# A change to a kernel

A Trainium2 kernel in Tile. Each change is traced through the code before it is run; then its result is given, and at the end why.

## The inputs

From the reference program:

~~~python
kernel_name = 'mk_gps_d1_gnn_r16_1fc262'
~~~

The reference program's inputs, by name, type and shape:

~~~text
x: float32 [3125, 256]
src: int32 [100000]
dst: int32 [100000]
L0_gnn_theta_w: float32 [256, 256]
L0_gnn_theta_b: float32 [256]
L0_gnn_phi_w: float32 [256, 256]
L0_gnn_phi_b: float32 [256]
L0_mix_w_qkv: float32 [1536, 256]
L0_mix_w_out: float32 [256, 512]
L0_mix_b_out: float32 [256]
L0_ffn_Wr: float32 [256, 8]
L0_ffn_br: float32 [8]
L0_ffn_ln_g: float32 [8, 256]
L0_ffn_ln_b: float32 [8, 256]
L0_ffn_W1: float32 [8, 256, 1024]
L0_ffn_b1: float32 [8, 1024]
L0_ffn_W2: float32 [8, 1024, 256]
L0_ffn_b2: float32 [8, 256]
~~~

## The kernel

This version passes the check below. Parts that the changes do not touch are left out, as marked.

~~~python
from contextlib import ExitStack
import concourse.bass as bass
import concourse.tile as tile
from concourse import mybir
from concourse._compat import with_exitstack
from concourse.masks import make_identity
F32 = mybir.dt.float32
BF16 = mybir.dt.bfloat16
I32 = mybir.dt.int32
I16 = mybir.dt.int16
U32 = mybir.dt.uint32
AF = mybir.ActivationFunctionType
OP = mybir.AluOpType
AX = mybir.AxisListType
PSUM = bass.MemoryType.PSUM
DRAM = bass.MemoryType.DRAM
P = 128
N = 3125
NT = 25
NP = NT * P
TAIL = N - (NT - 1) * P
D = 256
NE = 100000
T = 782
EP = P * T
HEADS, DH = 8, 64
INNER = HEADS * DH
E = 8
H = 1024
FC = H // P
SM = 4 + FC
EPS = 1e-5
NEG = -1.0e38
GROUPS = ((12, 25), (6, 12), (1, 6), (0, 1))
STEPS = (240, 161, 228, 153)
CAPS = (512, 256, 256)
G = len(GROUPS)
COL = [sum(STEPS[:g]) for g in range(G + 1)]
# ... lines 39 to 45 stand in the diff
KR = EP // KEYS
# ... lines 47 to 53 stand in the diff
    clock = {"now": 0.0, "edges": 0, "tasks": 0, "pe": 0.0}
    def on_pe(us):
        clock["pe"] = max(clock["pe"], clock["now"]) + us / TICK
    def row_index(ap):
        return bass.IndirectOffsetOnAxis(ap=ap, axis=0)
    issued = []
    ahead = []
# ... lines 61 to 67 left out
    def gather(to, table, index):
        got = nc.gpsimd.indirect_dma_start(out=to, out_offset=None, in_=table, in_offset=row_index(index))
        behind([got])
    def scatter(*rows):
        put = []
        for table, index, of in rows:
# ... lines 74 to 78 left out
    s_d = dram.tile([EP + 1, D], F32, name="s_d")
    c_d = dram.tile([NP + P, D], F32, name="c_d")
    xs_d = [dram.tile([E * cap + 2 * P * (GROUPS[g][1] - GROUPS[g][0]), D], F32, name=f"xs_d{g}")
            for g, cap in enumerate(CAPS)]
    ys_d = [dram.tile([E * cap + 1, D], F32, name=f"ys_d{g}") for g, cap in enumerate(CAPS)]
    ident = keep.tile([P, P], F32, name="ident")
    make_identity(nc, ident)
    win = ExitStack()
    wide = win.enter_context(tc.tile_pool(name="win", bufs=WN))
    mm = win.enter_context(tc.tile_pool(name="mm", bufs=2, space=PSUM))
    early = ExitStack()
    ea = early.enter_context(tc.tile_pool(name="early", bufs=1))
    apart = ea.tile([P, P], I32, name="apart")
# ... lines 92 to 101 stand in the diff
    nc.vector.tensor_scalar(wraps_b, apart, float(1 - P), None, op0=OP.is_equal)
    ones = keep.tile([P, P], F32, name="ones")
    nc.vector.memset(ones, 1.0)
    count = keep.tile([P, E], F32, name="count")
    nc.gpsimd.iota(count, pattern=[[1, E]], base=0, channel_multiplier=0, allow_small_or_imprecise_dtypes=True)
    one_h = keep.tile([P, 1], BF16, name="one_h")
    nc.vector.memset(one_h, 1.0)
    node = keep.tile([P, NT], F32, name="node")
    nc.gpsimd.iota(node, pattern=[[P, NT]], base=0, channel_multiplier=1, allow_small_or_imprecise_dtypes=True)
    lane = node[:, 0:1]
    eps = keep.tile([P, 1], F32, name="eps")
    nc.vector.memset(eps, EPS)
    real = keep.tile([P, 1], F32, name="real")
    nc.vector.tensor_scalar(real, lane, float(TAIL), None, op0=OP.is_lt)
    dstI = ea.tile([P, T], I32, name="dstI")
# ... lines 117 to 127 stand in the diff
    br_sb = keep.tile([1, E], F32, name="br_sb")
    b2_sb = keep.tile([E, D], F32, name="b2_sb")
    sm = keep.tile([P, SM, E], F32, name="sm")
    bad = keep.tile([P, G], F32, name="bad")
    share = keep.tile([P, 2, NT], F32, name="share")
    slot_i = keep.tile([P, 2, NT], I32, name="slot_i")
    from_i = keep.tile([P, 2, NT], I32, name="from_i")
    full = keep.tile([P, E], F32, name="full")
# ... lines 136 to 141 left out
        for i0 in range(0, NT - 1, 6):
# ... lines 143 to 150 left out
    def normalize(to, of, mean, rs):
        nc.vector.tensor_scalar(to, of, mean, rs, op0=OP.subtract, op1=OP.mult)
    def norm_stages(work, ps, i, wb=None, b_rows=None, held=None):
        mean, var = moments(work, x_sb[:, i, :], 0)
        rs = work.tile([P, 1], F32, name="rs")
        nc.scalar.activation(rs, var, AF.Sqrt, bias=eps)
        yield
        nc.vector.reciprocal(rs, rs)
        xn = work.tile([P, D], F32, name="xn")
        normalize(xn, x_sb[:, i, :], mean, rs)
        tr = ps.tile([P, 2, P], F32, name="tr")
# ... lines 162 to 173 stand in the diff
            nc.scalar.copy(held["bt"][:, i % 5, :], bp)
            if i % 5 == 4:
                nc.sync.dma_start(b_rows[:, i - 4:i + 1, :], held["bt"])
    def skewed(pieces, stages, also):
        pieces = list(pieces)
        for k in range(len(pieces) + max(ago for _, ago in stages)):
            for stage, ago in stages:
# ... lines 181 to 184 left out
    def search(pool, work, ps, flat):
        table = flat.rearrange("(r t) -> r t", t=KEYS)
# ... lines 187 to 193 left out
        nc.gpsimd.iota(row, pattern=[[1, NP]], base=0, channel_multiplier=0)
# ... lines 195 to 200 left out
        run = pool.tile([P, NT], F32, name="run")
        nc.vector.tensor_reduce(run, past_p, AX.X, OP.add)
        keys = {}
        def fetch():
            run_i = pool.tile([P, NT], I32, name="run_i")
            nc.vector.tensor_copy(run_i, run)
            for i in reversed(range(NT)):
# ... lines 208 to 214 stand in the diff
            hit = pool.tile([P, KEYS], BF16, name="hit", bufs=2)
            nc.vector.tensor_scalar(hit, keys[i], node[:, i:i + 1], 0.0, op0=OP.is_ge, op1=OP.add,
                                    accum_out=upto[:, i:i + 1])
# ... lines 218 to 232 stand in the diff
            nc.vector.tensor_copy(fl[:, 0, g:g + 1], firsts[g])
            nc.vector.tensor_copy(fl[:, 1, g:g + 1], lasts[g])
# ... lines 235 to 242 stand in the diff
        nc.vector.tensor_scalar(to, to, ok, None, op0=OP.mult)
        valid = pool.tile([P, n], F32, name="valid")
        nc.vector.tensor_scalar(valid, fl[:, 1, 0:n], 0.0, None, op0=OP.is_ge)
        nc.vector.tensor_tensor(to, to, valid, OP.mult)
        dump = pool.tile([P, 1], F32, name="dump")
        nc.vector.tensor_scalar(dump, lane, float(DUMP), None, op0=OP.add)
        nc.vector.tensor_scalar(valid, fl[:, 1, 0:n], dump, None, op0=OP.subtract)
        nc.vector.tensor_tensor(to, to, valid, OP.mult)
        nc.vector.tensor_scalar(carry_i[:, 0:n], to, dump, None, op0=OP.add)
        new = pool.tile([P, P], F32, name="new")
        rows = pool.tile([P, 2, P], F32, name="rows")
        for g in range(n):
            rows_p = ps.tile([P, 2, P], F32, name="mm")
            for k in range(2):
                nc.tensor.transpose(rows_p[:, k, :], fl[:, k, g:g + 1].to_broadcast([P, P]), ident)
            yield 2
            if g == 0:
                nc.vector.memset(new[:, 0:1], 1.0)
            else:
                nc.vector.tensor_tensor(new[:, 0:1], rows_p[:, 0, 0:1], rows[:, 1, P - 1:P], OP.not_equal)
            rows = pool.tile([P, 2, P], F32, name="rows")
            nc.vector.tensor_copy(rows, rows_p)
            nc.vector.tensor_tensor(new[:, 1:P], rows[:, 0, 1:P], rows[:, 1, 0:P - 1], OP.not_equal)
            nc.vector.tensor_tensor(through[:, g, :], rows[:, 0, :], rows[:, 1, :], OP.not_equal)
            nc.vector.tensor_tensor(through[:, g, :], through[:, g, :], new, OP.add)
            nc.vector.tensor_scalar(through[:, g, :], through[:, g, :], NEG, None, op0=OP.mult)
# ... lines 269 to 275 left out
    def carry(pool, ps, g, last, chain):
        lt_p = ps.tile([P, 2, P], F32, name="mm")
        for c in range(2):
            nc.tensor.transpose(lt_p[:, c, :], last[:, c * P:(c + 1) * P], ident)
        on_pe(0.7)
        yield 3
        st = pool.tile([P, 2, P], F32, name="ct", bufs=2)
        for c in range(2):
            nc.vector.tensor_tensor_scan(st[:, c, :], through[:, g, :], lt_p[:, c, :],
                                         chain[0][:, c, P - 1:P] if chain else 0.0, op0=OP.add, op1=OP.max)
        chain[:] = [st]
        yield 2
        cr_p = ps.tile([P, D], F32, name="mm")
        for c in range(2):
            nc.tensor.transpose(cr_p[:, c * P:(c + 1) * P], st[:, c, :], ident)
        on_pe(0.7)
        yield 3
        cr = pool.tile([P, D], F32, name="cr", bufs=1)
# ... lines 294 to 310 stand in the diff
        give = work.tile([P, 2 * D], F32, name="give")
        nc.scalar.copy(give, am)
        yield 5
        nc.vector.tensor_max(r1, r1, r2)
        nc.vector.tensor_add(r1, r1, give[:, 0:D])
        yield 1
        nc.vector.scalar_tensor_tensor(xi, r1, 0.0, give[:, D:2 * D], op0=OP.max, op1=OP.add)
        yield 1
        mean, var = moments(work, xi, 1)
        rs = work.tile([P, 2], F32, name="rs1")
        nc.vector.tensor_scalar(rs[:, 0:1], var, EPS, None, op0=OP.add)
        nc.vector.reciprocal(rs[:, 1:2], rs[:, 0:1])
        nc.vector.tensor_scalar(rs[:, 1:2], rs[:, 1:2], var, EPS, op0=OP.mult, op1=OP.add)
# ... lines 324 to 332 stand in the diff
            nc.tensor.transpose(tr[:, c, :], xt[:, c * P:(c + 1) * P], ident)
        on_pe(0.6)
        yield 3
        xtT = work.tile([P, 2, P], F32, name="xtT")
        nc.scalar.copy(xtT, tr)
        yield 2
        lg = ps.tile([P, E], F32, name="mm")
        nc.tensor.matmul(lg, ones[0:1, :], br_sb, start=True, stop=False)
        for c in range(2):
# ... lines 342 to 351 stand in the diff
        nc.vector.tensor_sub(s1, top[:, :, 1], top[:, :, 0])
        nc.scalar.activation(s1, s1, AF.Exp)
        yield 4
        nc.vector.tensor_scalar(s0, s1, 1.0, None, op0=OP.add)
        nc.vector.reciprocal(s0, s0)
        nc.vector.tensor_mul(s1, s1, s0)
        which = ro.tile([P, nt, 2], F32, name="which")
        nc.vector.tensor_copy(which, top_i[:, :, 0:2])
        yield 1
        pick = ro.tile([P, 2, nt, E], F32, name="pick")
# ... lines 362 to 365 left out
    def slots(ro, ps, g, pick):
        (i0, i1), cap = GROUPS[g], CAPS[g]
        nt = i1 - i0
# ... lines 369 to 372 left out
        cnt_p = ps.tile([P, 2, nt, E], F32, name="mm")
# ... lines 374 to 378 left out
        upto = ro.tile([P, E, nt], F32, name="upto_e")
# ... lines 380 to 386 left out
        nc.vector.tensor_scalar(over, rank, float(cap), None, op0=OP.is_ge)
# ... lines 388 to 391 left out
        base = ro.tile([P, E], F32, name="base")
        nc.vector.tensor_scalar(base, count, float(cap), None, op0=OP.mult)
# ... lines 394 to 402 left out
        nc.vector.tensor_tensor(mine, pick, rank[:, None, :, :].to_broadcast([P, 2, nt, E]), OP.mult)
        slot_f = ro.tile([P, 2, nt], F32, name="slot_f")
        nc.vector.tensor_reduce(slot_f, mine, AX.X, OP.add)
        nc.vector.tensor_scalar(from_i[:, :, i0:i1], slot_f, float(E * cap), None, op0=OP.min)
        out2 = ro.tile([P, nt], F32, name="out2")
        nc.vector.tensor_scalar(out2, slot_f[:, 1, :], float(E * cap), float(nt * P), op0=OP.is_ge, op1=OP.mult)
        nc.vector.tensor_tensor(slot_f[:, 1, :], slot_f[:, 1, :], out2, OP.add)
# ... lines 410 to 434 stand in the diff
                    between[f]()
                yield
            self.second(FC)
            self.behind = [hT, w2t, done, {}]
        def second(self, f):
            if self.behind is None:
                return
            hT, w2t, done, yp = self.behind
            ns = self.n // P
            per = FC * ns // FC
            if f and f * per % FC == 0:
                done(f * per // FC - 1, yp[f * per // FC - 1])
            if f == FC:
                return
            for k in range(f * per, (f + 1) * per):
# ... lines 450 to 456 stand in the diff
            for f in range(FC + 1):
                self.second(f)
                yield
    def room(least=0.25):
        return max(least, clock["pe"] - clock["now"] - 2)
    class Stream:
        def __init__(self, wts, act, ps):
            self.wts, self.act, self.ps = wts, act, ps
            self.lots, self.through, self.open = [], set(), True
# ... lines 466 to 485 stand in the diff
                e = self.lots[u][1]
                xe = self.held["xe", u] = self.act.tile([P, 2, ROWS], F32, name="xe")
# ... lines 488 to 504 stand in the diff
                        yield room()
                    units.behind = None
                    if not self.open:
                        break
# ... lines 509 to 555 stand in the diff
                held["xe", e] = act.tile([P, 2, ROWS], F32, name="xe")
                for c in range(2):
                    nc.vector.tensor_scalar(held["xe", e][:, c, 0:P], xT[:, c, :], sm[:, c, e:e + 1],
                                            sm[:, 2 + c, e:e + 1], op0=OP.mult, op1=OP.add)
        scaled(0)
        o = act.tile([P, D], F32, name="o", bufs=1)
        def second_bias():
            bt_p = mm.tile([E, P], F32, name="mm")
            nc.tensor.transpose(bt_p, full, ident)
            bt = act.tile([E, P], F32, name="bt", bufs=1)
            nc.vector.tensor_copy(bt, bt_p)
            held["bt"] = bt
        def add_bias():
            bb = mm.tile([P, D], F32, name="mm")
            nc.tensor.matmul(bb, held["bt"], b2_sb, start=True, stop=True)
            nc.vector.tensor_add(o, x_sb[:, i, :], bb)
        units = Units(ps, act, P, True)
        for e in range(E):
            def done(r, yp, e=e):
                nc.vector.scalar_tensor_tensor(o, yp, full[:, e:e + 1], o, op0=OP.mult, op1=OP.add)
            between = {1: lambda e=e: scaled(e + 1)}
# ... lines 577 to 585 stand in the diff
        n = rows_in(i)
        nc.sync.dma_start(out[i * P:i * P + n, :], o[0:n])
    def all_of(steps):
        for _ in steps:
            pass
    ET = mybir.EngineType
# ... lines 592 to 594 left out
    work = first.enter_context(tc.tile_pool(name="first", bufs=3))
    once = first.enter_context(tc.tile_pool(name="once", bufs=1))
    ps1 = first.enter_context(tc.tile_pool(name="first_p", bufs=2, space=PSUM))
    ps0 = first.enter_context(tc.tile_pool(name="past_p", bufs=1, space=PSUM))
    wb = once.tile([P, 2, D], F32, name="wb")
    nc.scalar.dma_start(am_w[:, :, 0:D], thetaT.rearrange("(c p) o -> p c o", p=P))
    nc.scalar.dma_start(wb, phiT.rearrange("(c p) o -> p c o", p=P))
    run, keys, run_keys = search(ea, once, ps0, dst)
# ... lines 603 to 609 left out
    skewed((norm_stages(work, ps1, i, wb, b_rows, b_held) for i in range(NT)), ((4, 5), (3, 4), (2, 3), (1, 2), (0, 0)), {8: run_keys})
    first.close()
    ea = early.enter_context(tc.tile_pool(name="early2", bufs=1))
    wkv = ea.tile([P, 2, 2 * INNER], F32, name="wkv")
    nc.scalar.dma_start(wkv, wkvT.rearrange("(c p) e -> p c e", p=P))
    mixp = early.enter_context(tc.tile_pool(name="mix", bufs=2))
# ... lines 616 to 619 left out
    ok = ea.tile([P, 1], F32, name="ok")
# ... lines 621 to 648 left out
    def order():
# ... lines 650 to 652 left out
        fl = ea.tile([P, 2, G + 1], F32, name="fl")
# ... lines 654 to 658 left out
        prev_p = mm.tile([P, G], F32, name="mm")
# ... lines 660 to 673 left out
        nc.vector.tensor_reduce(rise, flag, AX.X, OP.add)
        nc.vector.tensor_add(bad[:, 0:1], bad[:, 0:1], rise)
        yield 1
        all_p = mm.tile([P, 1], F32, name="mm")
        nc.tensor.matmul(all_p, ones, bad[:, 0:1], start=True, stop=True)
        yield 2
        nc.vector.tensor_scalar(ok, all_p, 0.0, None, op0=OP.is_equal)
# ... lines 681 to 688 stand in the diff
        wkv_h = wkv.rearrange("p c (h e) -> p (c h) e", e=DH)
        nc.vector.tensor_reduce(wm, wkv_h, AX.X, OP.add)
        nc.vector.tensor_scalar(wm, wm, 1.0 / DH, None, op0=OP.mult)
        nc.vector.tensor_tensor(wkv_h, wkv_h, wm[:, :, None].to_broadcast([P, 4 * HEADS, DH]), OP.subtract)
    def mixer(i):
# ... lines 694 to 700 stand in the diff
        nc.scalar.activation(sq, kv.rearrange("p k (h e) -> p (k h) e", e=DH), AF.Square)
        vn = mixp.tile([P, INNER], F32, name="vn")
        nc.scalar.copy(vn, kv[:, 1, :])
        yield 3
        var = mixp.tile([P, 2 * HEADS], F32, name="var")
        nc.vector.tensor_reduce(var, sq, AX.X, OP.add)
        yield 2
        rs = mixp.tile([P, 2 * HEADS], F32, name="rsk")
        nc.scalar.activation(rs, var, AF.Sqrt, bias=eps, scale=1.0 / DH)
# ... lines 710 to 721 left out
    def mixer_product():
# ... lines 723 to 725 left out
        for s in range(2):
            half = slice(s * DH, (s + 1) * DH)
# ... lines 728 to 731 left out
            gp = mm.tile([P, D], F32, name="mm")
# ... lines 733 to 736 left out
            mp = mm.tile([P, D], F32, name="mm")
# ... lines 738 to 742 left out
    def start(task, at=None):
        clock["tasks"] += 1
        tasks.append([clock["now"] if at is None else at, clock["tasks"], task])
    def tick():
        while True:
# ... lines 748 to 750 left out
            one = min(due)
            before_it = len(issued)
            wait = next(one[2], None)
            if wait is None:
                tasks.remove(one)
            else:
                one[0] += wait
            clock["now"] += len(issued) - before_it
    late = ExitStack()
    at_hand = {}
# ... lines 761 to 767 stand in the diff
        at_hand["ffn"] = Stream(at_hand["wts"], at_hand["act"], at_hand["ffp"])
        start(at_hand["ffn"].go())
    class Both:
        def tile(self, shape, dt, name):
            return (at_hand["amp"] if name == "am" else mm).tile(shape, dt, name=name)
    both_ps = Both()
    def all_done(some):
        return not any(t[2] is one for t in tasks for one in some)
    def group(g):
        i0, i1 = GROUPS[g]
# ... lines 778 to 796 stand in the diff
        made = []
# ... lines 798 to 805 stand in the diff
        put = []
# ... lines 807 to 813 stand in the diff
        ffn.add(g)
# ... lines 815 to 844 stand in the diff
        return [(a, b - a) for a, b in zip(at, at[1:])]
    def folding():
        for g in range(G):
            last = None
            rows = s_d[1 + P * COL[g]:1 + P * COL[g + 1], :].rearrange("(p t) d -> p t d", t=STEPS[g])
            for w, (t0, n) in enumerate(starts(g)):
                for j in range(n):
                    while clock["edges"] < COL[g] + t0 + j + LAG and clock["edges"] < T + LAG:
                        yield 1
                    last = fold(wins[g, w], j, COL[g] + t0 + j, last)
# ... lines 855 to 886 left out
    sum_p = mm.tile([1, G], F32, name="mm")
# ... lines 888 to 897 left out
    with tc.If(wrong > 0), tc.tile_pool(name="general", bufs=1) as ge:
        flat_d = dram.tile([EP], I32, name="flat_d")
        dstI = ge.tile([P, T], I32, name="dstI")
        with tc.tile_pool(name="sort", bufs=1) as so, tc.tile_pool(name="sort_w", bufs=2) as sw, \
                tc.tile_pool(name="sort_p", bufs=1, space=PSUM) as ps:
            LOW = 64
# ... lines 904 to 917 left out
            for step in range(2):
# ... lines 919 to 935 left out
                base = sw.tile([P, LOW], F32, name="base")
# ... lines 937 to 945 left out
                    run_ = sw.tile([P, T], F32, name="run")
# ... lines 947 to 954 left out
            nc.vector.tensor_scalar(dstI, rec[:, :, 0], -1.0, float(N - 1), op0=OP.mult, op1=OP.add)
            nc.vector.tensor_copy(srcI, rec[:, :, 1])
            nc.sync.dma_start(flat_d.rearrange("(p t) -> p t", p=P), dstI)
        load_x()
        with tc.tile_pool(name="again", bufs=1) as ag, tc.tile_pool(name="again_w", bufs=2) as aw, \
                tc.tile_pool(name="again_mm", bufs=2, space=PSUM) as ps, \
# ... lines 961 to 970 stand in the diff
            nc.sync.dma_start(c_rows, low.to_broadcast([P, NT, D]))
            for i in range(NT):
                all_of(norm_stages(aw, ps1, i))
            rows = s_d[1:1 + EP, :].rearrange("(p t) d -> p t d", t=T)
            last = None
            for t0 in range(0, T, W):
                n = min(W, T - t0)
# ... lines 978 to 980 left out
                for j in range(n):
                    last = fold(g, j, t0 + j, last)
                nc.sync.dma_start(rows[:, t0:t0 + n, :], g[:, 0:n, :])
            all_of(carry(ag, ps, 0, last, []))
        with tc.tile_pool(name="all", bufs=2) as al, tc.tile_pool(name="all_w", bufs=2) as aw, \
                tc.tile_pool(name="all_p", bufs=2, space=PSUM) as ps, \
                tc.tile_pool(name="all_mm", bufs=1, space=PSUM) as pm:
# ... lines 988 to 1007 stand in the diff
    import numpy as np
    import concourse.bacc as bacc
    from concourse.bass_utils import run_bass_kernel_spmd
    a = np.asarray
    qkv = a(L0_mix_w_qkv)
    fill = np.zeros(EP - NE, np.int32)
    small = np.concatenate([a(L0_ffn_ln_g).reshape(E, 2, P), a(L0_ffn_ln_b).reshape(E, 2, P),
                            a(L0_ffn_b1).reshape(E, FC, P)], axis=1).transpose(2, 1, 0)
    arrays = {
# ... lines 1017 to 1019 left out
        "thetaT": a(L0_gnn_theta_w).T,
        "phiT": a(L0_gnn_phi_w).T,
        "gbias": np.concatenate([a(L0_gnn_theta_b), a(L0_gnn_phi_b)])[None],
        "wq": qkv[:INNER],
        "wkvT": qkv[INNER:].T,
        "woT": a(L0_mix_w_out).T,
        "bout": a(L0_mix_b_out)[None],
# ... lines 1027 to 1034 stand in the diff
    nc = bacc.Bacc("TRN2", target_bir_lowering=False, num_devices=1)
    args = [nc.dram_tensor(k, v.shape, mybir.dt.from_np(v.dtype), kind="ExternalInput").ap()
            for k, v in arrays.items()]
    args.append(nc.dram_tensor("out", (N, D), F32, kind="ExternalOutput").ap())
    with tile.TileContext(nc) as tc:
        gps_layer(tc, *args)
    return run_bass_kernel_spmd(nc, [arrays], core_ids=[0]).results[0]["out"]
~~~

## The check

Each version is built for the chip and then run in the instruction-level simulator with its race detector on. The run must end, and the outputs must be finite and agree with the reference within bounds. A version can fail by a data race, a semaphore race, a deadlock, NaN or inf, wrong values, a read of memory that it has not written, or a refusal by the build. The simulator fills memory that was never written with NaN and refuses most reads of bytes that still belong to an earlier tile. Tile gives a tile its slot at its first write; tiles of one tag take their slots in the order in which the code first writes them, while other ready work may be reordered; a deadlock over slots is found when the kernel is built. The race detector takes semaphore waits and drains, with what follows from them, as order. Queue order serves between TensorE's matmuls and transposes, except in the row-tile case below; on another engine it does not order a compute instruction's write after an earlier compute instruction's read, whatever the distance. It also counts as data races, when nothing orders them, two engines on one PSUM bank and 32-partition quadrant, reads included; two matmuls from different row tiles of one tiling mode into one bank and quadrant; and two Pool instructions in which different Q7 cores both read or both write the same 16 partitions, the cores being counted from each operand's start partition. A wait on an engine's compute instruction covers its earlier compute instructions. Most reads of SBUF or PSUM bytes last written under another tensor's name are refused, padding included.

## Change 1, to the kernel above

~~~diff
--- before.py
+++ after.py
@@ -39,7 +39,7 @@
 W = 8
 WN = 4
 LAG, CARRIED, PER_MIX = 6, 4, 8
-PER_TILE = (6, 5, 4, 6)
+PER_TILE = (4, 5, 4, 6)
 TICK = 1.25
 ROWS = 256
 KEYS = 391
@@ -47,7 +47,7 @@
 DUMP = NP
 @with_exitstack
 def gps_layer(ctx: ExitStack, tc: tile.TileContext, x, src, dst, thetaT, phiT, gbias, wq, wkvT,
-              woT, bout, wr, br, small, w1, w2, b2, out):
+              woT, bout, wr, br, small, w12, b2, out):
     nc = tc.nc
     keep = ctx.enter_context(tc.tile_pool(name="keep", bufs=1))
     dram = ctx.enter_context(tc.tile_pool(name="dram", bufs=1, space=DRAM))
@@ -92,10 +92,13 @@
     nc.gpsimd.iota(apart, pattern=[[1, P]], base=0, channel_multiplier=-1)
     before = keep.tile([P, P], F32, name="before")
     nc.vector.tensor_scalar(before, apart, 0.0, None, op0=OP.is_gt)
-    one_more = keep.tile([P, P], F32, name="one_more")
-    nc.vector.tensor_scalar(one_more, apart, -1.0, None, op0=OP.is_equal)
-    wraps = keep.tile([P, P], F32, name="wraps")
-    nc.vector.tensor_scalar(wraps, apart, float(P - 1), None, op0=OP.is_equal)
+    def to_next(pool, apart):
+        one_more = pool.tile([P, P], F32, name="one_more")
+        nc.vector.tensor_scalar(one_more, apart, -1.0, None, op0=OP.is_equal)
+        wraps = pool.tile([P, P], F32, name="wraps")
+        nc.vector.tensor_scalar(wraps, apart, float(P - 1), None, op0=OP.is_equal)
+        return one_more, wraps
+    following = to_next(ea, apart)
     one_less = ea.tile([P, P], F32, name="one_less")
     nc.vector.tensor_scalar(one_less, apart, 1.0, None, op0=OP.is_equal)
     wraps_b = ea.tile([P, P], F32, name="wraps_b")
@@ -117,11 +120,17 @@
     srcI = keep.tile([P, T], I32, name="srcI")
     cut = keep.tile([P, T], F32, name="cut")
     x_sb = keep.tile([P, NT, D], F32, name="x_sb")
-    xnT = keep.tile([P, NT, 2, P], F32, name="xnT")
-    xn2 = xnT.rearrange("p i c k -> p i (c k)")
+    SPLIT = GROUPS[0][0]
+    xn_lo = keep.tile([P, SPLIT, D], F32, name="xn_lo")
+    xn_hi = keep.tile([P, NT - SPLIT, D], F32, name="xn_hi")
+    def xn2(i):
+        return xn_lo[:, i, :] if i < SPLIT else xn_hi[:, i - SPLIT, :]
+    def xnT(i, c=None):
+        rows = xn2(i).rearrange("p (c k) -> p c k", c=2)
+        return rows if c is None else rows[:, c, :]
     end_i = keep.tile([P, NT], I32, name="end_i")
     carry_i = keep.tile([P, G], I32, name="carry_i")
-    through = keep.tile([P, G, P], F32, name="through")
+    through = keep.tile([P, G, P], BF16, name="through")
     am_w = keep.tile([P, 2, 2 * D], F32, name="am_w")
     bias = keep.tile([1, 2 * D], F32, name="bias")
     wr_sb = keep.tile([P, 2, E], F32, name="wr_sb")
@@ -162,12 +171,12 @@
         for c in range(2):
             nc.tensor.transpose(tr[:, c, :], xn[:, c * P:(c + 1) * P], ident)
         yield
-        nc.scalar.copy(xnT[:, i], tr)
+        nc.scalar.copy(xnT(i), tr)
         yield
         if wb is not None:
             bp = ps.tile([P, D], F32, name="bp")
             for c in range(2):
-                nc.tensor.matmul(bp, xnT[:, i, c, :], wb[:, c, :], start=(c == 0), stop=(c == 1))
+                nc.tensor.matmul(bp, xnT(i, c), wb[:, c, :], start=(c == 0), stop=(c == 1))
             yield
             if i % 5 == 0:
                 held["bt"] = work.tile([P, 5, D], F32, name="bt", bufs=2)
@@ -208,7 +217,7 @@
                 keys[i] = pool.tile([P, KEYS], I32, name=f"keys{i}")
                 gather(keys[i], table, run_i[:, i:i + 1])
         return run, keys, fetch
-    def places(pool, ps, run, keys, bound):
+    def places(pool, ps, run, keys, bound, following):
         upto = pool.tile([P, NT + 1], F32, name="upto")
         nc.vector.memset(upto[:, NT:NT + 1], 0.0)
         for i in reversed(range(NT)):
@@ -218,15 +227,15 @@
             yield 2
         nc.vector.scalar_tensor_tensor(upto[:, 0:NT], run, float(KEYS), upto[:, 0:NT], op0=OP.mult, op1=OP.add)
         next_p = ps.tile([P, NT], F32, name="mm")
-        nc.tensor.matmul(next_p, one_more, upto[:, 0:NT], start=True, stop=False)
-        nc.tensor.matmul(next_p, wraps, upto[:, 1:NT + 1], start=False, stop=True)
+        nc.tensor.matmul(next_p, following[0], upto[:, 0:NT], start=True, stop=False)
+        nc.tensor.matmul(next_p, following[1], upto[:, 1:NT + 1], start=False, stop=True)
         yield 2
         has = pool.tile([P, NT], F32, name="has")
         nc.vector.tensor_tensor(has, upto[:, 0:NT], next_p, OP.is_gt)
         nc.vector.tensor_tensor(has, has, upto[:, 0:NT], OP.mult)
         for (i0, i1), most in bound:
             nc.vector.tensor_scalar(end_i[:, i0:i1], has[:, i0:i1], float(most), None, op0=OP.min)
-    def borders(pool, ps, firsts, lasts, ok):
+    def borders(pool, ps, firsts, lasts, ok, following):
         n = len(firsts)
         fl = pool.tile([P, 2, n + 1], F32, name="fl")
         for g in range(n):
@@ -235,8 +244,8 @@
         nc.vector.memset(fl[:, 1, n:n + 1], -2.0)
         yield 1
         next_p = ps.tile([P, n], F32, name="mm")
-        nc.tensor.matmul(next_p, one_more, fl[:, 1, 0:n], start=True, stop=False)
-        nc.tensor.matmul(next_p, wraps, fl[:, 1, 1:n + 1], start=False, stop=True)
+        nc.tensor.matmul(next_p, following[0], fl[:, 1, 0:n], start=True, stop=False)
+        nc.tensor.matmul(next_p, following[1], fl[:, 1, 1:n + 1], start=False, stop=True)
         yield 2
         to = pool.tile([P, n], F32, name="to")
         nc.vector.tensor_tensor(to, fl[:, 1, 0:n], next_p, OP.not_equal)
@@ -294,17 +303,21 @@
         nc.vector.tensor_copy(cr, cr_p)
         yield 3
         scatter((c_d[:], carry_i[:, g:g + 1], cr))
-    def token_tile(work, ps, i, table, top, top_i):
-        xi = x_sb[:, i, :]
+    def last_rows(work, i, table):
         r1 = work.tile([P, D], F32, name="r1", bufs=4)
         gather(r1, table, end_i[:, i:i + 1])
-        r2 = work.tile([P, D], F32, name="r2", bufs=4)
-        nc.sync.dma_start(r2, c_d[i * P:(i + 1) * P, :])
+        return r1
+    def carried_rows(work, i, n):
+        r2 = work.tile([P, 3, D], F32, name="r2")
+        nc.sync.dma_start(r2[:, 0:n, :], c_d[i * P:(i + n) * P, :].rearrange("(i p) d -> p i d", p=P))
+        return r2
+    def token_tile(work, ps, i, r1, r2, top, top_i):
+        xi = x_sb[:, i, :]
         yield 2
         am = ps.tile([P, 2 * D], F32, name="am")
         nc.tensor.matmul(am, ones[0:1, :], bias, start=True, stop=False)
         for c in range(2):
-            nc.tensor.matmul(am, xnT[:, i, c, :], am_w[:, c, :], start=False, stop=False)
+            nc.tensor.matmul(am, xnT(i, c), am_w[:, c, :], start=False, stop=False)
         nc.tensor.matmul(am[:, D:2 * D], ident, xi, start=False, stop=True)
         on_pe(3.1)
         yield 3
@@ -324,9 +337,11 @@
         nc.scalar.activation(rs, rs, AF.Sqrt)
         yield 4
         nc.vector.reciprocal(rs, rs)
+        off = work.tile([P, 1], F32, name="off")
+        nc.vector.scalar_tensor_tensor(off, mean, -1.0, rs[:, 0:1], op0=OP.mult, op1=OP.mult)
         xt = work.tile([P, D], F32, name="xt")
-        normalize(xt, xi, mean, rs[:, 0:1])
-        nc.scalar.activation(xn2[:, i, :], xt, AF.Copy, scale=rs[:, 1:2])
+        nc.scalar.activation(xt, xi, AF.Identity, bias=off, scale=rs[:, 0:1])
+        nc.scalar.activation(xn2(i), xt, AF.Copy, scale=rs[:, 1:2])
         yield 3
         tr = ps.tile([P, 2, P], F32, name="mm")
         for c in range(2):
@@ -342,10 +357,8 @@
             nc.tensor.matmul(lg, xtT[:, c, :], wr_sb[:, c, :], start=False, stop=(c == 1))
         on_pe(0.5)
         yield 6
-        logit = work.tile([P, E], F32, name="logit")
-        nc.vector.tensor_copy(logit, lg)
-        nc.vector.max(top, logit)
-        nc.vector.max_index(top_i, top, logit)
+        nc.vector.max(top, lg)
+        nc.vector.max_index(top_i, top, lg)
     def shares(ro, i0, i1, top, top_i, made):
         nt = i1 - i0
         s0, s1 = share[:, 0, i0:i1], share[:, 1, i0:i1]
@@ -410,25 +423,27 @@
         nc.vector.tensor_copy(slot_i[:, :, i0:i1], slot_f)
     def rows_in(i):
         return P if i < NT - 1 else TAIL
-    def load_w1(pool, e, queue, name="w1t"):
-        w1t = pool.tile([P, 2, FC, P], F32, name=name)
-        queue.dma_start(w1t, w1[e])
-        return w1t
-    def load_w2(pool, e, queue, name="w2t"):
-        w2t = pool.tile([P, FC, D], F32, name=name)
-        queue.dma_start(w2t, w2[e])
-        return w2t
+    HALF = FC * D
+    def first_of(w):
+        return w.rearrange("p (c f k) -> p c f k", c=2, f=FC)
+    def second_of(w):
+        return w.rearrange("p (f d) -> p f d", f=FC)
+    def load_w(pool, e, queue):
+        w = pool.tile([P, 2 * HALF], F32, name="w")
+        queue.dma_start(w, w12[e])
+        return first_of(w[:, 0:HALF]), second_of(w[:, HALF:2 * HALF])
     class Units:
         def __init__(self, ps, act, n, whole=False):
             self.ps, self.act, self.n, self.behind, self.whole = ps, act, n, None, whole
         def run(self, e, w1t, xe, w2t, done, between):
             n = self.n
-            hT = self.act.tile([P, FC, ROWS], F32, name="hT")
+            hT = []
             for f in range(FC):
                 hp = self.ps.tile([P, ROWS], F32, name="hp")
                 for c in range(2):
                     nc.tensor.matmul(hp[:, 0:n], w1t[:, c, f, :], xe[:, c, 0:n], start=(c == 0), stop=(c == 1))
-                nc.scalar.activation(hT[:, f, 0:n], hp[:, 0:n], AF.Gelu, bias=sm[:, 4 + f, e:e + 1])
+                hT.append(self.act.tile([P, ROWS], F32, name="hT", bufs=14))
+                nc.scalar.activation(hT[f][:, 0:n], hp[:, 0:n], AF.Gelu, bias=sm[:, 4 + f, e:e + 1])
                 on_pe(n / P * 0.46)
                 self.second(f)
                 if f in between:
@@ -450,7 +465,7 @@
                 r, q = k // FC, k % FC
                 if q == 0:
                     yp[r] = self.ps.tile([P, D], F32, name="yp")
-                nc.tensor.matmul(yp[r], hT[:, q, r * P:(r + 1) * P], w2t[:, q, :], start=(q == 0),
+                nc.tensor.matmul(yp[r], hT[q][:, r * P:(r + 1) * P], w2t[:, q, :], start=(q == 0),
                                  stop=(q == FC - 1 and self.whole))
             on_pe(per * 0.46)
         def last(self):
@@ -466,20 +481,26 @@
             self.held = {}
         def add(self, g):
             self.lots += [(g, e, h) for e in range(E) for h in range(CAPS[g] // ROWS)]
-        def of(self, what, g, e, h):
-            n = CAPS[g] // ROWS
-            return what[g][0:E * CAPS[g]].rearrange("(e p h s) d -> e h p s d", p=P, h=n, s=ROWS // P)[e, h]
-        def rows(self, u):
-            if u < len(self.lots) and ("xs", u) not in self.held:
-                xs = self.held["xs", u] = self.act.tile([P, ROWS // P, D], F32, name="xs", bufs=4)
-                nc.scalar.dma_start(xs, self.of(xs_d, *self.lots[u]))
+        def two(self, what, v):
+            g, e, h = self.lots[2 * v]
+            one = CAPS[g] == 2 * ROWS
+            rows = what[g][e * CAPS[g]:e * CAPS[g] + 2 * ROWS]
+            return rows.rearrange("(k p s) d -> p k s d", p=P, k=1 if one else 2)
+        def at(self, to):
+            return xn_hi[:, 4 * to:4 * to + 4, :]
+        def as_two(self, rows, v):
+            return rows.rearrange("p (k s) d -> p k s d", k=1 if CAPS[self.lots[2 * v][0]] == 2 * ROWS else 2)
+        def rows(self, v):
+            if 2 * v < len(self.lots) and ("xs", v) not in self.held:
+                xs = self.held["xs", v] = self.at(v % 2)
+                nc.scalar.dma_start(self.as_two(xs, v), self.two(xs_d, v))
         def turn(self, u):
-            if ("xs", u) in self.held and ("tr", u) not in self.held:
+            if ("xs", u // 2) in self.held and ("tr", u) not in self.held:
                 tr = self.held["tr", u] = self.ps.tile([P, 2, ROWS], F32, name="trf", bufs=1)
                 for c in range(2):
                     for r in range(ROWS // P):
                         nc.tensor.transpose(tr[:, c, r * P:(r + 1) * P],
-                                            self.held["xs", u][:, r, c * P:(c + 1) * P], ident)
+                                            self.held["xs", u // 2][:, u % 2 * 2 + r, c * P:(c + 1) * P], ident)
                 on_pe(ROWS / P * 0.6)
         def scaled(self, u):
             if ("tr", u) in self.held and ("xe", u) not in self.held:
@@ -488,17 +509,13 @@
                 for c in range(2):
                     nc.scalar.activation(xe[:, c, :], self.held["tr", u][:, c, :], AF.Identity,
                                          bias=sm[:, 2 + c, e:e + 1], scale=sm[:, c, e:e + 1])
-        def next_w1(self, q):
-            self.held["w1", q] = load_w1(self.wts, q % E, nc.scalar)
-        def next_w2(self, q):
-            self.held["w2", q] = load_w2(self.wts, q % E, nc.scalar)
+        def next_w(self, q):
+            self.held["w", q] = load_w(self.wts, q % E, nc.scalar)
         def go(self):
             units = Units(self.ps, self.act, ROWS)
-            ns = ROWS // P
             u, q = 0, -1
-            self.next_w1(0)
-            self.next_w1(1)
-            self.next_w2(0)
+            for k in range(3):
+                self.next_w(k)
             while True:
                 if u == len(self.lots):
                     for _ in units.last():
@@ -509,47 +526,49 @@
                     while u == len(self.lots):
                         yield 1
                 if ("xe", u) not in self.held:
-                    for k in range(3):
-                        self.rows(u + k)
+                    self.rows(u // 2)
                     yield 8
                     self.turn(u)
                     yield 2
                     self.scaled(u)
                     yield 2
                 g, e, h = self.lots[u]
-                ys = self.act.tile([P, ns, D], F32, name="ys")
+                v = u // 2
+                if u % 2 == 0:
+                    ys = self.at(2) if v % 2 else self.act.tile([P, 4, D], F32, name="ys", bufs=1)
                 def done(r, yp, u=u, ys=ys):
                     g, e, h = self.lots[u]
                     nc.tensor.matmul(yp, ident[0:E, e:e + 1].to_broadcast([E, P]), b2_sb, start=False, stop=True)
-                    nc.scalar.copy(ys[:, r, :], yp)
-                    if r == ns - 1:
-                        nc.scalar.dma_start(self.of(ys_d, g, e, h), ys)
+                    nc.scalar.copy(ys[:, u % 2 * 2 + r, :], yp)
+                    if u % 2 and r:
+                        nc.scalar.dma_start(self.two(ys_d, u // 2), self.as_two(ys, u // 2))
                         if u + 1 == len(self.lots) or self.lots[u + 1][0] != g:
                             self.through.add(g)
-                between = {1: lambda: self.rows(u + 3), 4: lambda: self.turn(u + 1), 6: lambda: self.scaled(u + 1)}
+                between = {4: lambda: self.turn(u + 1), 6: lambda: self.scaled(u + 1)}
+                if u % 2 == 0:
+                    between[1] = lambda: self.rows(v + 1)
                 if h == 0:
                     q += 1
                     if q:
-                        between[0] = lambda: self.next_w1(q + 1)
-                    between[7] = lambda: self.next_w2(q + 1)
-                for _ in units.run(e, self.held["w1", q], self.held["xe", u], self.held["w2", q], done, between):
+                        between[7] = lambda: self.next_w(q + 2)
+                w1t, w2t = self.held["w", q]
+                for _ in units.run(e, w1t, self.held["xe", u], w2t, done, between):
                     yield room()
                 u += 1
-            self.next_w1(q + 2)
-            self.next_w2(q + 2)
-            for e in range(2):
-                for what in ("w1", "w2"):
-                    dense_held[what, e] = self.held[what, q + 1 + e]
-    def dense_tile(act, ps, mm, i, pick, held, next_w1, next_w2, ahead_of):
+            self.next_w(q + 3)
+            for e in range(3):
+                dense_w[e] = self.held["w", q + 1 + e]
+    def dense_tile(act, ps, mm, i, pick, w, next_w):
         by = act.tile([P, 2, E], F32, name="by", bufs=1)
         for k in range(2):
             nc.vector.tensor_scalar(by[:, k, :], pick[:, k, 0, :], share[:, k, i:i + 1], None, op0=OP.mult)
         nc.vector.tensor_add(full, by[:, 0, :], by[:, 1, :])
         tr = mm.tile([P, 2, P], F32, name="mm")
         for c in range(2):
-            nc.tensor.transpose(tr[:, c, :], xn2[:, i, c * P:(c + 1) * P], ident)
+            nc.tensor.transpose(tr[:, c, :], xn2(i)[:, c * P:(c + 1) * P], ident)
         xT = act.tile([P, 2, P], F32, name="xT", bufs=1)
         nc.vector.tensor_copy(xT, tr)
+        held = {}
         yield 1
         def scaled(e):
             if e < E:
@@ -577,9 +596,8 @@
             if e == 0:
                 between.update({2: second_bias, 4: add_bias})
             if e:
-                between[0] = lambda e=e: next_w1(e - 1 + ahead_of)
-                between[7] = lambda e=e: next_w2(e - 1 + ahead_of)
-            for _ in units.run(e, held["w1", e], held["xe", e], held["w2", e], done, between):
+                between[7] = lambda e=e: next_w(e - 1)
+            for _ in units.run(e, w[e][0], held["xe", e], w[e][1], done, between):
                 yield 1
         for _ in units.last():
             yield 1
@@ -681,8 +699,8 @@
         yield 1
         firsts = [dstI[:, COL[g]:COL[g] + 1] for g in range(G)]
         lasts = [dstI[:, COL[g + 1] - 1:COL[g + 1]] for g in range(G)]
-        yield from borders(ea, mm, firsts, lasts, ok)
-        yield from places(ea, mm, run, keys, [(GROUPS[g], P * COL[g + 1]) for g in range(G)])
+        yield from borders(ea, mm, firsts, lasts, ok, following)
+        yield from places(ea, mm, run, keys, [(GROUPS[g], P * COL[g + 1]) for g in range(G)], following)
     dots_p = p1.tile([P, 4, P], F32, name="dots_p")
     def mixer_weights():
         wm = ea.tile([P, 2 * 2 * HEADS], F32, name="wm")
@@ -694,7 +712,7 @@
         kv = p2.tile([P, 2, INNER], F32, name="kv")
         for k in range(2):
             for c in range(2):
-                nc.tensor.matmul(kv[:, k, :], xnT[:, i, c, :], wkv[:, c, k * INNER:(k + 1) * INNER],
+                nc.tensor.matmul(kv[:, k, :], xnT(i, c), wkv[:, c, k * INNER:(k + 1) * INNER],
                                  start=(c == 0), stop=(c == 1))
         yield 6
         sq = mixp.tile([P, 2 * HEADS, DH], F32, name="sq")
@@ -761,7 +779,7 @@
     chain = []
     def open_late():
         early.close()
-        for name, n in (("tok", 2), ("route", 1), ("wts", 2), ("act", 2), ("end", 4)):
+        for name, n in (("tok", 2), ("route", 1), ("wts", 3), ("act", 2), ("end", 2)):
             at_hand[name] = late.enter_context(tc.tile_pool(name=name, bufs=n))
         at_hand["ffp"] = late.enter_context(tc.tile_pool(name="ffp", bufs=2, space=PSUM))
         at_hand["amp"] = late.enter_context(tc.tile_pool(name="amp", bufs=1, space=PSUM))
@@ -778,19 +796,27 @@
         ro = at_hand["route"]
         top = ro.tile([P, i1 - i0, E], F32, name="top")
         top_i = ro.tile([P, i1 - i0, E], U32, name="top_i")
+        tok = at_hand["tok"]
+        table = s_d[0:1 + P * COL[g + 1], :]
+        r1 = {}
         if g == G - 1:
-            for e in (2, 3):
-                dense_w1(e)
-                dense_w2(e)
-        yield from carry(at_hand["tok"], mm, g, clock["last"], chain)
+            r1[i0] = last_rows(tok, i0, table)
+            for e in (3, 4):
+                into_windows(e)
+        yield from carry(tok, mm, g, clock["last"], chain)
         yield CARRIED
         mine = []
         for i in range(i0, i1):
-            one = token_tile(at_hand["tok"], both_ps, i, s_d[0:1 + P * COL[g + 1], :], top[:, i - i0, :],
-                             top_i[:, i - i0, :])
+            if (i - i0) % 3 == 0:
+                r2 = carried_rows(tok, i, min(3, i1 - i))
+            if i not in r1:
+                r1[i] = last_rows(tok, i, table)
+            one = token_tile(tok, both_ps, i, r1[i], r2[:, (i - i0) % 3, :], top[:, i - i0, :], top_i[:, i - i0, :])
             mine.append(one)
             start(one)
             yield PER_TILE[g]
+        if g == G - 1:
+            start(combines(1))
         while not all_done(mine):
             yield 1
         yield 1
@@ -798,8 +824,8 @@
         yield from shares(ro, i0, i1, top, top_i, made)
         yield 1
         if g == G - 1:
-            yield from dense_tile(at_hand["act"], at_hand["ffp"], mm, 0, made[0], dense_held, dense_w1,
-                                  dense_w2, 4)
+            clock["dense"] = True
+            yield from dense_tile(at_hand["act"], at_hand["ffp"], mm, 0, made[0], dense_w, next_dense)
             return
         yield from slots(ro, mm, g, made[0])
         yield 6
@@ -807,7 +833,7 @@
         for i in range(i0, i1):
             n = rows_in(i)
             for k in range(2):
-                put.append((xs_d[g][:], slot_i[0:n, k, i:i + 1], xn2[0:n, i, :]))
+                put.append((xs_d[g][:], slot_i[0:n, k, i:i + 1], xn2(i)[0:n]))
         scatter(*put)
         yield 6
         ffn = at_hand["ffn"]
@@ -815,30 +841,48 @@
         ffn.open = g < G - 2
         while g not in ffn.through:
             yield 1
-        yield 24
-        for i in range(i0, i1):
-            start(combine(g, i))
-            yield 4
-    dense_held = {}
-    def dense_w1(e):
-        if e < E:
-            dense_held["w1", e] = (load_w1(wide, e, nc.sync, "g") if e // 2 % 2 else
-                                         load_w1(at_hand["wts"], e, nc.sync))
-    def dense_w2(e):
-        if e < E:
-            dense_held["w2", e] = (load_w2(wide, e, nc.sync, "g") if e // 2 % 2 else
-                                         load_w2(at_hand["wts"], e, nc.sync))
-    def combine(g, i):
+        if g == 0:
+            yield 24
+            yield from combines(g)
+        elif g == G - 2:
+            while "dense" not in clock:
+                yield 1
+            yield 20
+            yield from combines(g)
+    dense_w = {}
+    def into_windows(e):
+        halves = []
+        for k in range(2):
+            half = wide.tile([P, HALF], F32, name="g")
+            nc.sync.dma_start(half, w12[e, :, k * HALF:(k + 1) * HALF])
+            halves.append(half)
+        dense_w[e] = first_of(halves[0]), second_of(halves[1])
+    def next_dense(e):
+        if e < 3:
+            dense_w[e + 5] = load_w(at_hand["wts"], e + 5, nc.sync)
+    def combine(g, i, nt):
         n = rows_in(i)
-        y = [at_hand["end"].tile([P, D], F32, name=f"y{k}") for k in range(2)]
-        for k in range(2):
-            gather(y[k][0:n], ys_d[g][:], from_i[0:n, k, i:i + 1])
+        y = [at_hand["end"].tile([P, 2, D], F32, name=f"y{k}") for k in range(2)]
+        for t in range(nt):
+            for k in range(2):
+                gather(y[k][0:n, t, :], ys_d[g][:], from_i[0:n, k, i + t:i + t + 1])
+            yield 1
         yield 6
-        nc.vector.scalar_tensor_tensor(y[0][0:n], y[0][0:n], share[0:n, 0, i:i + 1], x_sb[0:n, i, :],
-                                       op0=OP.mult, op1=OP.add)
-        nc.vector.scalar_tensor_tensor(y[1][0:n], y[1][0:n], share[0:n, 1, i:i + 1], y[0][0:n],
-                                       op0=OP.mult, op1=OP.add)
-        nc.sync.dma_start(out[i * P:i * P + n, :], y[1][0:n])
+        for t in range(nt):
+            for k, also in enumerate((x_sb[0:n, i + t, :], y[0][0:n, t, :])):
+                nc.vector.scalar_tensor_tensor(y[k][0:n, t, :], y[k][0:n, t, :], share[0:n, k, i + t:i + t + 1], also,
+                                               op0=OP.mult, op1=OP.add)
+            yield 1
+        rows = out[i * P:i * P + n] if nt == 1 else out[i * P:(i + nt) * P].rearrange("(t p) d -> p t d", p=P)
+        nc.sync.dma_start(rows, y[1][0:n, 0, :] if nt == 1 else y[1])
+    def combines(g):
+        i0, i1 = GROUPS[g]
+        whole = i1 - (i1 == NT)
+        for i in range(i0, whole, 2):
+            start(combine(g, i, min(2, whole - i)))
+            yield 8
+        if i1 == NT:
+            start(combine(g, NT - 1, 1))
     def starts(g):
         n = -(-STEPS[g] // W)
         at = [STEPS[g] * k // n for k in range(n + 1)]
@@ -961,10 +1005,13 @@
                 tc.tile_pool(name="again_p", bufs=1, space=PSUM) as ps1:
             run, keys, run_keys = search(ag, ag, ps1, flat_d)
             run_keys()
-            all_of(places(ag, ps, run, keys, [((0, NT), EP)]))
+            apart = ag.tile([P, P], I32, name="apart")
+            nc.gpsimd.iota(apart, pattern=[[1, P]], base=0, channel_multiplier=-1)
+            following = to_next(ag, apart)
+            all_of(places(ag, ps, run, keys, [((0, NT), EP)], following))
             yes = ag.tile([P, 1], F32, name="yes")
             nc.vector.memset(yes, 1.0)
-            all_of(borders(ag, ps, [dstI[:, 0:1]], [dstI[:, T - 1:T]], yes))
+            all_of(borders(ag, ps, [dstI[:, 0:1]], [dstI[:, T - 1:T]], yes, following))
             cuts(dstI, 0, T)
             low = ag.tile([P, 1, D], F32, name="low")
             nc.vector.memset(low, NEG)
@@ -988,20 +1035,17 @@
             for i in range(NT):
                 top = al.tile([P, 1, E], F32, name="top")
                 top_i = al.tile([P, 1, E], U32, name="top_i")
-                all_of(token_tile(al, pm, i, s_d[:], top[:, 0, :], top_i[:, 0, :]))
+                all_of(token_tile(al, pm, i, last_rows(al, i, s_d[:]), carried_rows(al, i, 1)[:, 0, :], top[:, 0, :],
+                                  top_i[:, 0, :]))
                 made = []
                 all_of(shares(al, i, i + 1, top, top_i, made))
-                held = {}
-                def next_w1(e):
-                    if e < E:
-                        held["w1", e] = load_w1(aw, e, nc.sync)
-                def next_w2(e):
-                    if e < E:
-                        held["w2", e] = load_w2(aw, e, nc.sync)
-                for e in range(2):
-                    next_w1(e)
-                    next_w2(e)
-                all_of(dense_tile(al, ps, pm, i, made[0], held, next_w1, next_w2, 2))
+                w = {}
+                def next_w(e):
+                    if e + 2 < E:
+                        w[e + 2] = load_w(aw, e + 2, nc.sync)
+                for e in range(-2, 0):
+                    next_w(e)
+                all_of(dense_tile(al, ps, pm, i, made[0], w, next_w))
 def kernel(x, src, dst, L0_gnn_theta_w, L0_gnn_theta_b, L0_gnn_phi_w, L0_gnn_phi_b, L0_mix_w_qkv,
            L0_mix_w_out, L0_mix_b_out, L0_ffn_Wr, L0_ffn_br, L0_ffn_ln_g, L0_ffn_ln_b, L0_ffn_W1,
            L0_ffn_b1, L0_ffn_W2, L0_ffn_b2):
@@ -1027,8 +1071,8 @@
         "wr": a(L0_ffn_Wr),
         "br": a(L0_ffn_br)[None],
         "small": small,
-        "w1": a(L0_ffn_W1).reshape(E, 2, P, FC, P).transpose(0, 2, 1, 3, 4),
-        "w2": a(L0_ffn_W2).reshape(E, FC, P, D).transpose(0, 2, 1, 3),
+        "w12": np.concatenate([a(L0_ffn_W1).reshape(E, 2, P, H).transpose(0, 2, 1, 3).reshape(E, P, 2 * H),
+                               a(L0_ffn_W2).reshape(E, FC, P, D).transpose(0, 2, 1, 3).reshape(E, P, FC * D)], axis=2),
         "b2": a(L0_ffn_b2),
     }
     arrays = {f"in_{k}": np.ascontiguousarray(v) for k, v in arrays.items()}
~~~

### Trace

1. The hunks in order.
   - `PER_TILE` group 0 goes from 6 to 4, and `w1, w2` become `w12`.
   - `one_more` and `wraps` move from `keep` to a pool given to `to_next`.
   - `xnT` splits into `xn_lo` [P,12,D] and `xn_hi` [P,13,D], and `through` becomes BF16.
   - `places` and `borders` take `following`.
   - `r1` and `r2` are fetched outside `token_tile`, and `r2` is [P,3,D].
   - `xt` comes from ScalarE with a bias `off`, and `max` reads PSUM `lg` directly.
   - `load_w` loads 16 KiB per partition, and `hT` becomes eight 1 KiB tiles, `bufs=14`.
   - Stream staging moves into `xn_hi`, in pairs of lots. `wts` has 3 slots and `end` has 2.
   - Dense weights come from the stream, from `into_windows` and from `next_dense`.
   - `combine` handles two tiles, and groups 1 and 2 are combined later.
   - The general branch and the host arrays follow suit.

2. Does `w12` hold what the views expect? W1 becomes [E,P,2,H], flattened c, then f, then k, 2048 columns. W2 follows as f, then d, 2048 columns. `HALF = FC * D` = 2048, and `first_of` with c=2, f=8 gives k=128. `into_windows` slices at 0, 2048 and 4096. The values match, and the argument order is `w12, b2` on both sides.

3. Is `following` alive at its uses? It is written from `apart` in the "early" pool. `order()` uses it, and `early.close()` comes only in `open_late`. Rebinding `ea` opens a second pool without closing the first. The general branch makes its own `apart` and pair. Unprinted uses of the old names cannot be judged.

4. BF16 `through`: values are 0, 1 or 2, then times -1e38. -2e38 lies within bf16 range, and 0 is exact where a run continues. A state near -1e38 plus -2e38 is -3e38, still finite. The elementwise and scan forms convert their inputs to fp32, and there is no reduction here. No harm follows.

5. `off` = mean * -1 * rs, so Identity gives x*rs - mean*rs, the old value up to rounding. `off` is written after the reciprocal and read next. `nc.vector.max(top, lg)` reads one fp32 PSUM tensor of 8 elements. `max_index` takes `top` from SBUF and `lg` from PSUM, so at most one tensor input is in PSUM. The Trainium skill's PSUM page allows such VectorE reads.

6. Does staging in `xn_hi` overwrite live rows? `at(0..2)` covers indices 0 to 11, tiles 12 to 23, all of group 0. The mixers read them before `open_late`. The last group 0 readers are the `scatter(*put)` entries `xn2(i)[0:n]`, emitted before `ffn.add(0)`. The stream issues `rows(0)` only once lots exist. Groups 1 to 3 use tiles 0 to 11, which are in `xn_lo`. The write after read is an ordinary tracked dependency.

7. Pair indexing. For cap 512, lot (e,h): `k=1`, DRAM row p*4+s, and the tile uses s = `u % 2 * 2 + r` = 2h+r, as before. For cap 256, lots 2v and 2v+1 are experts e and e+1: row k*256 + p*2 + s, slot 2k+s. Group lot counts are 16, 8 and 8, all even, so no pair straddles a group.
   - At u=0, `between[1]` loads v=1 into `at(1)`.
   - At u=2, f=1, v=2 goes into `at(0)`. Its last reader `turn(1)` ran at u=0, f=4.
   - At u=30, `rows(16)` is refused by `2 * v < len`.
   - A group that arrives late takes the `("xe", u) not in self.held` path at even u.

8. `ys`: v=0 uses the act tile, v=1 `at(2)`, v=2 the act tile again. The closure keeps `ys=ys`, and odd u reuses it. `done(1)` of u=1 comes at `second(FC)` in u=2. The next write of that tag is in u=5, so one buffer serves.

9. `hT` slots: with ns=2, `second(f)` reads k=2f and 2f+1. Old `hT[q]` is last read at f=4+q//2. At f=4 the new `hT[4]` is written before `second(4)`, so 8+5=13 are live. At f=5 it is 6+6=12, and at f=7 it is 2+8=10. Fourteen are enough. In dense, with ns=1, old `hT[q]` is last read at f=q, so fewer are live.

10. Weights: q=0,1,2 are preloaded. At q=1, f=7, `second(7)` emits the last reads of w0, then `next_w(3)` takes its slot. At q=23 this loads 25. After `last()`, `next_w(26)` replaces 23. `dense_w[0..2]` are q=24,25,26, experts 0,1,2 modulo 8. Windows give 3 and 4. Dense e=1,2,3 load 5,6,7 over 0,1,2, each after `second(7)` of the previous expert. The general branch loads 0 and 1, then e+1 at each e≥1.

11. `into_windows` fills four "g" slots while `carry` still reads `last`. Could that lock? The fourth write waits for the window's release, which needs carry's transposes. Those need `last`, `ident` and an `mm` slot, nothing from that DMA. The old code also asked for four such tiles there. The early `r1` gather reads `s_d` and takes a free `r1` slot; its window stores stand in unprinted lines.

12. Faster group 0 pacing: `r1` is held to about +11 ticks and reused at +16. `r2` of tiles 0 to 2 is read by +18, and the third is asked for at +24. `mm` may have three wanted for two slots: a later `lg` waits for an earlier one's `max`, which depends on no later PSUM tile. That is a delay, not a cycle.

13. `combine`: group 0 gives pairs 12 to 23 and then tile 24 alone with `TAIL` rows. Group 1 has three pairs; group 2 has 1-2, 3-4 and 5. A pair's output `(t p) d -> p t d` covers full tiles only, and the single case stores only `[0:n, 0, :]`. Is `ys_d[1]` emitted before `combines(1)`? Group 3 starts after 782 edge steps. Group 1's lots follow step 401 plus the 16 lots of group 0. At about 12 ticks a lot they end near 640. `combines(2)` waits for its `through` and for `dense`. Dense needs the stream finished: by the same count near 820, against a dense start near 860. That is the thinner margin, and the old code needed the same event.

14. Space in the late phase, in bytes with visible tiles only:
   - `keep` 68,832 and windows 32,768, together 101,600.
   - `wts` 49,152, giving 150,752.
   - `act` 25,152 (14,336+4,096+4,096+64+1,024+1,024+512), giving 175,904.
   - `end` 8,192, giving 184,096.
   - `tok` about 21,900, giving about 206,000.
   - `route` about 5,500 with guesses for unprinted tiles, giving about 211,500.

   About 208 KiB is 212,992. It fits by little, and the unprinted tiles decide. The general branch has the windows closed or no larger weight demand, and is not the tight one.

15. Weighing: indices, values, lifetimes and slot orders all close. The riskiest new access is the stream's DMA into `xn_hi`, closed by group 0's `scatter(*put)` standing before `ffn.add(g)`. What remains is the SBUF total, which could be refused at build, and the clock-driven order of stream end and dense start. Neither is shown to fail by the printed lines, so a pass is forecast.

Verdict before the run: it passes the check (chance of passing: 75 in 100).

### Result

The version passed the check. It also gave the right result on a Trainium2 chip.

## Why change 1 passed

A near version deadlocked:

~~~text
DeadlockException: Deadlock detected!
Tile am_2750 (needed by I-2751, InstMatmult from kernel.py::318) is waiting for a slot of tag 'am' (without tag= or offset=, a tile's tag is its name) of pool 'amp' (bufs=1); all of that tag's slots are held by am_2727.
Tile w_2640 (needed by I-2641, InstDMACopy from kernel.py::433) is waiting for a slot of tag 'w' (without tag= or offset=, a tile's tag is its name) of pool 'wts' (bufs=2); all of that tag's slots are held by w_2636, w_2638.
[cut]
~~~

From that version to this one:

~~~diff
--- before.py
+++ after.py
@@ -780,5 +780,5 @@
     def open_late():
         early.close()
-        for name, n in (("tok", 2), ("route", 1), ("wts", 2), ("act", 2), ("end", 2)):
+        for name, n in (("tok", 2), ("route", 1), ("wts", 3), ("act", 2), ("end", 2)):
             at_hand[name] = late.enter_context(tc.tile_pool(name=name, bufs=n))
         at_hand["ffp"] = late.enter_context(tc.tile_pool(name="ffp", bufs=2, space=PSUM))
~~~

The easiest place to break is the weight prefetch. `for k in range(3): self.next_w(k)` first writes three tiles of tag `w` before any unit has read one. `("wts", 3)` gives each a slot.

Later loads trail a release. `between[7] = lambda: self.next_w(q + 2)` runs from q=1, after `self.second(f)` at f=7 has emitted the last reads of the weights of q-1. `next_w(q + 3)` follows `units.last()`.

The near version differs only in `("wts", 2)`. Its message shows `w_2640` waiting while `w_2636` and `w_2638` hold both slots: likely the third preload. The first slot frees only after the first expert's matmuls, and its second product needs Gelu outputs from ScalarE, the queue that also issues this load. `am_2750` waits for `am_2727`, whose reader `nc.scalar.copy(give, am)` is on ScalarE too, likely behind the blocked load. The message does not print that queue link.

The deciding rule comes from the code and the message: where `tc.manual_schedule` fixes the order of the queue that issues the load, tiles of one tag written before any of them can be released must not outnumber `bufs` when their last readers depend on work held behind the load on that queue. The near version gave no program for a chip; this version passed there.

The trace in hindsight. The forecast was right. Step 10 decided it: three preloads, then each refill after `second(7)`. It used the three slots listed in step 1 but never asked what fewer would do, so the risk the near version exposes was closed only implicitly. 

Recounted: `hT` peaks at 13 of 14, the stream has 32 lots, the last weights are q=24, 25, 26, and `act` is 25,152 bytes.

Step 14 rested on unprinted `route` tiles and on guesses about the general branch, step 13 on an estimate of 12 ticks a lot, and step 12 on guessed `mm` pacing. The pass settles the space doubt and the order of stream end and dense start.

To carry over. When a change merges weight tiles or deepens a prefetch, count the tiles of that tag first written before the first one's last reader is issued, compare with `bufs`, and check whether that reader depends on the queue that issues the load.
